# A change to a kernel

A Trainium2 kernel in Tile for eight cores. Each change is traced through the code before it is run; then its result is given, and at the end why.

## The inputs

From the reference program:

~~~python
kernel_name = 'mk_adj_preln_d1_adj_512_b7adfb'
_drawn_inputs = setup_float32
def setup_float32(seed: int = 0):
    np.random.seed(seed)
    _w = jnp.asarray
    def _rec_inputs():
        import jax
        import jax.numpy as jnp
        _gk = jax.random.key(0)
        x = -0.0002928 + 1 * jax.random.normal(jax.random.fold_in(_gk, 1), (2708, 512), jnp.float32)
        _a = jax.random.bernoulli(jax.random.fold_in(_gk, 2), 0.0118168, (2708, 2708))
        _a = jnp.logical_or(_a, jnp.swapaxes(_a, -1, -2))
        _a = jnp.logical_or(_a, jnp.eye(2708, dtype=bool))
        _af = _a.astype(jnp.float32)
        _af = _af * jax.random.uniform(jax.random.fold_in(_gk, 3), (2708, 2708), jnp.float32, 0.05, 1)
        adj = _af
        return x, adj
    x, adj = _rec_inputs()
    def _L0_gnn_setup():
        import jax, jax.numpy as jnp
        import numpy as np
        N, NFEAT, NHID = (8192, 512, 1024)
        def _gc(x, adj, W, b):
            return adj @ (x @ W) + b
        key = jax.random.key(0)
        ks = jax.random.split(key, 8)
        def glorot(k, shape):
            bound = 1.0 / np.sqrt(shape[0])
            return jax.random.uniform(k, shape, jnp.float32, -bound, bound)
        return {'x': jax.random.normal(ks[0], (N, NFEAT), jnp.float32), 'adj': jax.random.uniform(ks[1], (N, N), jnp.float32), 'W1': glorot(ks[2], (NFEAT, NHID)), 'b1': glorot(ks[3], (NHID,)), 'W2': glorot(ks[4], (NHID, NHID)), 'b2': glorot(ks[5], (NHID,)), 'W3': glorot(ks[6], (NHID, NFEAT)), 'b3': glorot(ks[7], (NFEAT,))}
    _L0_gnn_all = _L0_gnn_setup()
    _L0_gnn_in = {k: v for k, v in _L0_gnn_all.items() if k in ('W1', 'b1', 'W2', 'b2', 'W3', 'b3', )}
    del _L0_gnn_all
    return {
        "x": x,
        "adj": adj,
        "L0_gnn_W1": _L0_gnn_in["W1"],
        "L0_gnn_b1": _L0_gnn_in["b1"],
        "L0_gnn_W2": _L0_gnn_in["W2"],
        "L0_gnn_b2": _L0_gnn_in["b2"],
        "L0_gnn_W3": _L0_gnn_in["W3"],
        "L0_gnn_b3": _L0_gnn_in["b3"],
    }
def setup_float32(seed=0):
    import zlib
    import numpy as np
    out = dict(_drawn_inputs(seed))
    spreads = {}
    factors = {'L0_gnn_b1': 29.652, 'L0_gnn_b2': 200.0, 'L0_gnn_b3': 200.0}
    for name, (base, spread) in spreads.items():
        noise = np.random.default_rng([zlib.crc32(name.encode()), seed]).standard_normal(out[name].shape)
        drawn = base * np.exp(spread * noise) if base else spread * noise
        out[name] = jnp.asarray(drawn.astype(out[name].dtype))
    for name, factor in factors.items():
        out[name] = (out[name] * factor).astype(out[name].dtype)
    return out
def setup_inputs():
    return {k: jnp.asarray(v).astype(jnp.bfloat16) for k, v in setup_float32(0).items()}
~~~

## The kernel

This version passes the check below.

~~~python
from concourse import bass, mybir
from concourse.libnrt import PhysicalAddress
from concourse.masks import make_identity
from concourse.replica_groups import get_dma_mask_from_physical, logical_to_physical_core_id
F32 = mybir.dt.float32
BF = mybir.dt.bfloat16
ACT = mybir.ActivationFunctionType
ALU = mybir.AluOpType
ET = mybir.EngineType
N = 2708
D = 512
H = 1024
R = 8
S = 339
CW = 84
CLAST = N - CW
ROWS = 256 + CW
def input_shard_spec():
    return {}
def kernel(tc, ins, outs):
    nc = tc.nc
    x, adj = ins["x"], ins["adj"]
    W1, W2, W3 = ins["L0_gnn_W1"], ins["L0_gnn_W2"], ins["L0_gnn_W3"]
    b1, b2, b3 = ins["L0_gnn_b1"], ins["L0_gnn_b2"], ins["L0_gnn_b3"]
    out = outs[0]
    groups = [list(range(R))]
    from contextlib import ExitStack
    with ExitStack() as es:
        big = es.enter_context(tc.sbuf_pool(name="big", bufs=1))
        esA = es.enter_context(ExitStack())
        ps = es.enter_context(tc.psum_pool(name="ps", bufs=4))
        pst = es.enter_context(tc.psum_pool(name="pst", bufs=4))
        hbg = big.tile([128, R, D], BF, name="hbg")
        hcg = big.tile([112, 6, D], BF, name="hcg")
        y2g = [big.tile([128, R, 2, 256], BF, name=f"y2g{c}") for c in range(4)]
        y2gc = [big.tile([112, 6, 256], BF, name=f"y2gc{c}") for c in range(4)]
        y3g = big.tile([128, R, 2, D], BF, name="y3g")
        y3gc = big.tile([112, 6, D], BF, name="y3gc")
        og = [big.tile([128 if t < 2 else CW, R, D], BF, name=f"og{t}") for t in range(3)]
        ident = big.tile([128, 128], BF, name="ident")
        adjT = big.tile([128, 16, ROWS], BF, name="adjT")
        adjTc = big.tile([112, 6, ROWS], BF, name="adjTc")
        w1 = big.tile([128, 4, H], BF, name="w1")
        w2 = big.tile([128, 8, H], BF, name="w2")
        bb = big.tile([16, 128], BF, name="bb")
        bT = big.tile([128, 16], F32, name="bT")
        xo = big.tile([128, 3, D], BF, name="xo")
        z1T = big.tile([128, 4, ROWS], BF, name="z1T")
        h1T = big.tile([128, 8, ROWS], BF, name="h1T")
        h2T = big.tile([128, 8, ROWS], BF, name="h2T")
        pa = esA.enter_context(tc.sbuf_pool(name="pa", bufs=1))
        st = esA.enter_context(tc.sbuf_pool(name="st", bufs=6))
        spans = [(0, 1), (1, 2), (2, 4), (4, 6), (6, 8)]
        adjn = [pa.tile([128, 3, min(S * b + 1, N) - S * a], BF, name=f"adjn{a}") for a, b in spans]
        chunk_of = {r: (t, a) for t, (a, b) in zip(adjn, spans) for r in range(a, b)}
        adjc = pa.tile([128, 3, 6, 112], BF, name="adjc")
        eps = big.tile([128, 1], F32, name="eps")
        nc.vector.memset(eps[:], 1e-5)
        scr = big.tile([128, 1], F32, name="scr")
        make_identity(nc, ident[:])
        warm = big.tile([128, 512], BF, name="warm")
        nc.vector.memset(warm[:], 0.0)
        with tc.collective(replica_groups=groups, sems=16,
                           shared_outs=[t[:] for t in (hbg, hcg, *y2g, *y2gc, y3g, y3gc, *og)]) as cc:
            sems = iter(cc.sems)
            def gather(dst, src, pattern, **sizes):
                sem = next(sems)
                inc = cc.remote_dma_broadcast_einops(dst, src, remote_sem=sem, repeat=pattern, sizes=sizes or None)
                cc.wait_inc(sem, inc, acquire=[dst])
            xt = [pa.tile([128, 2, D], BF, name=f"xt{j}") for j in range(4)]
            def load_x(j):
                src = x[S * 2 * j:S * (2 * j + 2), :] if j < 3 else x[N - 2 * S:N, :]
                q = 0 if j < 3 else 8 * S - N
                nc.sync.dma_start(out=xt[j][:], in_=src.rearrange("(r q) f -> q r f", q=S)[q:q + 128])
            def load_adj(eng, rA, rC, j):
                a, b = spans[j]
                c0, c1 = S * a, min(S * b + 1, N)
                eng.dma_start(out=adjn[j][:, 0:2, :],
                              in_=adj[bass.ds(rA, 256), c0:c1].rearrange("(t p) f -> p t f", p=128))
                eng.dma_start(out=adjn[j][0:CW, 2, :], in_=adj[bass.ds(rC, CW), c0:c1])
            def row_regs(eng):
                pid = eng.partition_id()
                return pid == 0, eng.snap(pid * S), nc.s_assert_within(pid * S + 256 - ((pid + 1) // 8) * 5, 0, CLAST)
            load_x(0)
            load_x(1)
            own_root, rA, rC = row_regs(nc.scalar)
            nc.scalar.activation(scr[:], eps[:], ACT.Sqrt)
            load_adj(nc.scalar, rA, rC, 0)
            is_root, rowA, rowC = row_regs(nc.sync)
            load_adj(nc.sync, rowA, rowC, 1)
            nc.sync.dma_start(out=xo[:, 1, :], in_=x[bass.ds(rowA + 128, 128), :])
            nc.sync.dma_start(out=xo[0:CW, 2, :], in_=x[bass.ds(rowC, CW), :])
            load_x(2)
            load_adj(nc.sync, rowA, rowC, 2)
            load_x(3)
            load_adj(nc.sync, rowA, rowC, 3)
            load_adj(nc.sync, rowA, rowC, 4)
            nc.sync.dma_start(out=bb[0:8, :], in_=b1.rearrange("(m p) -> m p", p=128))
            nc.sync.dma_start(out=bb[8:16, :], in_=b2.rearrange("(m p) -> m p", p=128))
            def pack(r):
                c0 = S * r + 256 if r < 7 else CLAST
                ch, a = chunk_of[r]
                for ti in range(3):
                    n = 128 if ti < 2 else CW
                    nc.gpsimd.tensor_copy(adjc[0:n, ti, :, r * 14:(r + 1) * 14],
                                          ch[0:n, ti, c0 - S * a:c0 - S * a + CW].rearrange("i (p t) -> i t p", t=6))
            def pack_zeros():
                for ti in range(3):
                    n = 128 if ti < 2 else CW
                    nc.gpsimd.memset(adjc[0:n, ti, 5, 13:13 + 14 * 6 + 1:14], 0.0)
                    nc.gpsimd.memset(adjc[0:n, ti, 0:5, 98:99], 0.0)
            class Norm:
                def __init__(self, dst, src, p, n):
                    self.dst, self.src, self.p, self.n, self.raws = dst, src, p, n, {}
                    self.mv = st.tile([128, n, 2], F32, name=f"mv{n}")
                    self.rs = st.tile([128, n], F32, name=f"rs{n}")
                    self.nb = st.tile([128, n], F32, name=f"nb{n}")
                def raw(self, t):
                    p = self.p
                    self.raws[t] = st.tile([128, 6], F32, name="raw")
                    nc.vector.bn_stats(self.raws[t][0:p, :], self.src[0:p, t, :])
                def agg(self, t):
                    p = self.p
                    nc.vector.bn_aggr(self.mv[0:p, t, :], self.raws[t][0:p, :])
                def root(self):
                    p = self.p
                    nc.scalar.activation(self.rs[0:p, :], self.mv[0:p, :, 1], ACT.Sqrt, bias=eps[0:p, :])
                def recip(self):
                    p = self.p
                    nc.vector.reciprocal(self.rs[0:p, :], self.rs[0:p, :])
                def shift(self):
                    p = self.p
                    nc.vector.scalar_tensor_tensor(self.nb[0:p, :], self.mv[0:p, :, 0], -1.0, self.rs[0:p, :],
                                                   ALU.mult, ALU.mult)
                def apply(self, t):
                    p = self.p
                    nc.scalar.activation(self.dst[0:p, t, :], self.src[0:p, t, :], ACT.Relu,
                                         bias=self.nb[0:p, t:t + 1], scale=self.rs[0:p, t:t + 1])
            RT = ((0, 128), (128, 128), (256, CW))
            def evac(dst, src, on_act):
                if on_act:
                    nc.scalar.copy(dst, src)
                else:
                    nc.vector.tensor_copy(dst, src)
            def transposes_ab(r, on_act):
                ch, a = chunk_of[r]
                pt = pst.tile([128, 2, ROWS], BF, name="pt")
                for t in range(2):
                    c0 = S * (r - a) + 128 * t
                    for ti, (r0, n) in enumerate(RT):
                        nc.tensor.transpose(pt[:, t, r0:r0 + n], ch[0:n, ti, c0:c0 + 128], ident[0:n, 0:n])
                evac(adjT[:, 2 * r:2 * r + 2, :], pt[:], on_act)
            def transposes_c(k, on_act):
                pt = pst.tile([128, 2, ROWS], BF, name="pt")
                for t in range(2):
                    for ti, (r0, n) in enumerate(RT):
                        nc.tensor.transpose(pt[0:112, t, r0:r0 + n], adjc[0:n, ti, k + t, :], ident[0:n, 0:n])
                evac(adjTc[:, k:k + 2, :], pt[0:112, :, :], on_act)
            with tc.manual_schedule(engines={ET.PE, ET.DVE, ET.Activation, ET.Pool}):
                for i in range(9):
                    pw = pst.tile([128, 512], F32, name="pt")
                    nc.tensor.matmul(pw[:], warm[:, 0:128], warm[:], start=True, stop=True)
                acc = [ps.tile([128, ROWS], F32, name="acc") for m in range(4)]
                def s1(m, hb, p, at, first, last):
                    nc.tensor.matmul(acc[m][:], hb[0:p, m * 128:(m + 1) * 128], at, start=first, stop=last)
                h0 = [pa.tile([128, 2, D], BF, name=f"h0{j}") for j in range(4)]
                nm = [Norm(h0[j], xt[j], 128, 2) for j in range(4)]
                hol = pa.tile([128, 2, D], BF, name="hol")
                nb_ = Norm(hol[:, 0:1, :], xo[:, 1:2, :], 128, 1)
                nc_ = Norm(hol[:, 1:2, :], xo[:, 2:3, :], CW, 1)
                def s1a(r):
                    for m in range(4):
                        s1(m, h0[r // 2][:, r % 2, :], 128, adjT[:, 2 * r, :], r == 0, False)
                def keep_warm(n):
                    for i in range(n):
                        nc.tensor.matmul(acc[i % 4][:], warm[:, 0:128], warm[:, 0:ROWS], start=False, stop=False)
                D_, A_ = False, True
                def keep_warm(n):
                    for i in range(n):
                        nc.tensor.matmul(acc[i % 4][:], warm[:, 0:128], warm[:, 0:ROWS], start=False, stop=False)
                V_, A_ = False, True
                nm[0].raw(0)
                nm[0].raw(1)
                nm[0].agg(0)
                nm[0].agg(1)
                nm[0].root()
                nm[1].raw(0)
                nm[0].recip()
                nm[1].raw(1)
                nm[0].shift()
                nm[0].apply(0)
                transposes_ab(0, V_)
                transposes_ab(1, V_)
                pw = pst.tile([128, 512], F32, name="pt")
                for i in range(3):
                    nc.tensor.matmul(pw[:], warm[:, 0:128], warm[:], start=True, stop=True)
                s1a(0)
                nm[0].apply(1)
                nm[1].agg(0)
                nm[1].agg(1)
                nm[1].root()
                s1a(1)
                nb_.raw(0)
                nb_.agg(0)
                nb_.root()
                nm[1].recip()
                nm[1].shift()
                nm[1].apply(0)
                nm[2].raw(0)
                nb_.recip()
                nm[2].raw(1)
                nb_.shift()
                nm[2].agg(0)
                nm[2].agg(1)
                nm[1].apply(1)
                nm[2].root()
                nb_.apply(0)
                pack(0)
                pack(1)
                keep_warm(6)
                transposes_ab(2, V_)
                nm[2].recip()
                transposes_ab(3, V_)
                nm[2].shift()
                s1a(2)
                pack(2)
                gather(hbg[:], hol[:, 0, :], "R p f -> S p R f")
                nm[2].apply(0)
                nm[2].apply(1)
                nm[3].raw(0)
                nm[3].raw(1)
                nm[3].agg(0)
                nm[3].agg(1)
                nm[3].root()
                s1a(3)
                transposes_ab(4, V_)
                nm[3].recip()
                transposes_ab(5, V_)
                nm[3].shift()
                s1a(4)
                nm[3].apply(0)
                nm[3].apply(1)
                nc_.raw(0)
                nc_.agg(0)
                nc_.root()
                pack(3)
                transposes_ab(6, V_)
                nc_.recip()
                s1a(5)
                transposes_ab(7, V_)
                nc_.shift()
                nc_.apply(0)
                for r in range(4, 8):
                    pack(r)
                pack_zeros()
                gather(hcg[:], hol[0:CW, 1, :], "R (p t) f -> S (R p) t f", t=6)
                s1a(6)
                s1a(7)
                transposes_c(0, V_)
                transposes_c(2, A_)
                transposes_c(4, V_)
                nc.scalar.dma_start(out=w1[:], in_=W1.rearrange("(k p) n -> p k n", p=128))
                nc.scalar.dma_start(out=w2[:], in_=W2.rearrange("(k p) n -> p k n", p=128))
                for r in range(8):
                    for m in range(4):
                        s1(m, hbg[:, r, :], 128, adjT[:, 2 * r + 1, :], False, False)
                pb = pst.tile([128, 16], BF, name="pt")
                nc.tensor.transpose(pb[:], bb[:], ident[0:16, 0:16])
                nc.vector.tensor_copy(bT[:], pb[:])
                for m in range(4):
                    for t in range(6):
                        s1(m, hcg[:, t, :], 112, adjTc[:, t, :], False, t == 5)
                    if m % 2:
                        nc.scalar.copy(z1T[:, m, :], acc[m][:])
                    else:
                        nc.vector.tensor_copy(z1T[:, m, :], acc[m][:])
                def h1(m, ks, pm):
                    for k in ks:
                        nc.tensor.matmul(pm[:], w1[:, k, m * 128:(m + 1) * 128], z1T[:, k, :], start=k == 0, stop=k == 3)
                def h1_relu(m, pm):
                    if m % 2:
                        nc.vector.tensor_scalar(h1T[:, m, :], pm[:], bT[:, m:m + 1], 0.0, ALU.add, ALU.max)
                    else:
                        nc.scalar.activation(h1T[:, m, :], pm[:], ACT.Relu, bias=bT[:, m:m + 1])
                pms = [pst.tile([128, ROWS], F32, name="pt") for m in range(4)]
                for m in range(4):
                    h1(m, range(3), pms[m])
                for m in range(4):
                    h1(m, (3,), pms[m])
                    h1_relu(m, pms[m])
                for m in range(4, 8):
                    pm = ps.tile([128, ROWS], F32, name="acc")
                    h1(m, range(4), pm)
                    h1_relu(m, pm)
                esA.close()
                pb_ = es.enter_context(tc.sbuf_pool(name="pb", bufs=1, reuse_waits="tile"))
                w3 = pb_.tile([128, 8, D], BF, name="w3")
                b3b = pb_.tile([128, D], BF, name="b3b")
                xb = pb_.tile([128, 3, D], F32, name="xb")
                y2l = [pb_.tile([128, 3, 256], BF, name=f"y2l{c}") for c in range(4)]
                y3l = pb_.tile([128, 3, D], BF, name="y3l")
                yTp = es.enter_context(tc.sbuf_pool(name="yTp", bufs=2, reuse_waits="tile"))
                nc.scalar.dma_start(out=w3[:], in_=W3.rearrange("(k p) n -> p k n", p=128))
                nc.scalar.dma_start(out=b3b[:], in_=b3[:].unsqueeze(0).to_broadcast([128, D]))
                nc.scalar.dma_start(out=xo[:, 0, :], in_=x[bass.ds(rA, 128), :])
                def turn(dst, src, width):
                    pt = pst.tile([128, width], BF, name="pt")
                    for m in range(width // 128):
                        nc.tensor.transpose(pt[0:CW, m * 128:(m + 1) * 128], src[:, m, :], ident[:])
                    nc.vector.tensor_copy(dst, pt[0:CW, :])
                for c in range(4):
                    yT = yTp.tile([128, 2, CW], BF, name="yT")
                    pmA = pst.tile([128, 256], F32, name="pt")
                    pmB = pst.tile([128, 256], F32, name="pt")
                    pmC = pst.tile([128, 2, CW], F32, name="pt")
                    def y2_rows(pm, r0, ks):
                        for k in ks:
                            nc.tensor.matmul(pm[:], h1T[:, k, r0:r0 + 128], w2[:, k, c * 256:(c + 1) * 256],
                                             start=k == 0, stop=k == 7)
                    y2_rows(pmA, 0, range(7 if c == 0 else 0))
                    for m in range(2):
                        for k in range(8):
                            nc.tensor.matmul(pmC[:, m, :], w2[:, k, c * 256 + m * 128:c * 256 + (m + 1) * 128],
                                             h1T[:, k, 256:ROWS], start=k == 0, stop=k == 7)
                    nc.scalar.copy(yT[:], pmC[:])
                    y2_rows(pmA, 0, range(7 if c == 0 else 0, 8))
                    if c == 0:
                        y2_rows(pmB, 128, range(4))
                    nc.vector.tensor_copy(y2l[c][:, 0, :], pmA[:])
                    turn(y2l[c][0:CW, 2, :], yT, 256)
                    gather(y2gc[c][:], y2l[c][0:CW, 2, :], "R (p t) f -> S (R p) t f", t=6)
                    y2_rows(pmB, 128, range(4 if c == 0 else 0, 8))
                    nc.vector.tensor_copy(y2l[c][:, 1, :], pmB[:])
                    gather(y2g[c][:], y2l[c][:, 0:2, :], "R p t f -> S p R t f")
                def layer2(c0, c1):
                    for m in range(8):
                        c, f = m // 2, (m % 2) * 128
                        pm = ps.tile([128, c1 - c0], F32, name="acc")
                        for k in range(16):
                            nc.tensor.matmul(pm[:], y2g[c][:, k // 2, k % 2, f:f + 128], adjT[:, k, c0:c1],
                                             start=k == 0, stop=False)
                        for k in range(6):
                            nc.tensor.matmul(pm[:], y2gc[c][:, k, f:f + 128], adjTc[:, k, c0:c1],
                                             start=False, stop=k == 5)
                        nc.scalar.activation(h2T[:, m, c0:c1], pm[:], ACT.Relu, bias=bT[:, 8 + m:9 + m])
                def y3(ti):
                    r0, n = RT[ti]
                    pm = pst.tile([128, D], F32, name="pt")
                    for k in range(8):
                        nc.tensor.matmul(pm[0:n, :], h2T[:, k, r0:r0 + n], w3[:, k, :], start=k == 0, stop=k == 7)
                    nc.vector.tensor_copy(y3l[0:n, ti, :], pm[0:n, :])
                layer2(0, 256)
                y3(0)
                y3(1)
                gather(y3g[:], y3l[:, 0:2, :], "R p t f -> S p R t f")
                layer2(256, ROWS)
                pm = ps.tile([128, 4, CW], F32, name="acc")
                for m in range(4):
                    for k in range(8):
                        nc.tensor.matmul(pm[:, m, :], w3[:, k, m * 128:(m + 1) * 128], h2T[:, k, 256:ROWS],
                                         start=k == 0, stop=k == 7)
                y3T = pb_.tile([128, 4, CW], BF, name="y3T")
                nc.scalar.copy(y3T[:], pm[:])
                for ti, (r0, n) in enumerate(RT):
                    nc.gpsimd.tensor_tensor(xb[0:n, ti, :], xo[0:n, ti, :], b3b[0:n, :], ALU.add)
                po = [pst.tile([128, D], F32, name="pt") for _ in range(1)]
                def o_mm(pm, ti, ks, f0, f1):
                    r0, n = RT[ti]
                    for k in ks:
                        at, y = (adjT[:, k, r0:r0 + n], y3g[:, k // 2, k % 2, f0:f1]) if k < 16 else \
                            (adjTc[:, k - 16, r0:r0 + n], y3gc[:, k - 16, f0:f1])
                        nc.tensor.matmul(pm[0:n, 0:f1 - f0], at, y, start=k == 0, stop=k == 21)
                def o_add(pm, ti, f0, f1):
                    n = RT[ti][1]
                    nc.vector.tensor_tensor(og[ti][0:n, 0, f0:f1], pm[0:n, 0:f1 - f0], xb[0:n, ti, f0:f1], ALU.add)
                pcT = [ps.tile([128, CW], F32, name="acc") for _ in range(4)]
                def oT_mm(ks):
                    for k in ks:
                        for m in range(4):
                            at, y = (adjT[:, k, 256:ROWS], y3g[:, k // 2, k % 2, m * 128:(m + 1) * 128]) if k < 16 else \
                                (adjTc[:, k - 16, 256:ROWS], y3gc[:, k - 16, m * 128:(m + 1) * 128])
                            nc.tensor.matmul(pcT[m][:], y, at, start=k == 0, stop=k == 21)
                o_mm(po[0], 0, range(4), 0, D)
                turn(y3l[0:CW, 2, :], y3T, D)
                gather(y3gc[:], y3l[0:CW, 2, :], "R (p t) f -> S (R p) t f", t=6)
                o_mm(po[0], 0, range(4, 16), 0, D)
                oT_mm(range(8))
                o_mm(po[0], 0, range(16, 22), 0, D)
                o_add(po[0], 0, 0, D)
                oT_mm(range(8, 22))
                oT = pb_.tile([128, 4, CW], BF, name="oT")
                for m in range(4):
                    evac(oT[:, m, :], pcT[m][:], m % 2 == 1)
                pbh = pst.tile([128, 256], F32, name="pt")
                o_mm(pbh, 1, range(8), 0, 256)
                pt = pst.tile([128, D], BF, name="pt")
                for m in range(4):
                    nc.tensor.transpose(pt[0:CW, m * 128:(m + 1) * 128], oT[:, m, :], ident[:])
                o_add(pt, 2, 0, D)
                o_mm(pbh, 1, range(8, 22), 0, 256)
                o_add(pbh, 1, 0, 256)
                pbh = pst.tile([128, 256], F32, name="pt")
                o_mm(pbh, 1, range(22), 256, D)
                o_add(pbh, 1, 256, D)
                pieces = [(0, 0, D), (2, 0, D), (1, 0, 256), (1, 256, D)]
                osem = [next(sems) for _ in pieces]
                for arm in tc.SwitchCoreId([ET.Pool]):
                    rank = arm.logical % R
                    root = logical_to_physical_core_id(arm.logical - rank, arm.node_id_4)
                    pa_root = PhysicalAddress.from_phys(root, node_id=arm.node_id_4)
                    if rank == 0:
                        inc = sum(get_dma_mask_from_physical(
                            logical_to_physical_core_id(arm.logical + r, arm.node_id_4), root).bit_count()
                            for r in range(1, R))
                        for (ti, f0, f1), sem in zip(pieces, osem):
                            cc.wait_inc(sem, inc, acquire=[og[ti][:, 1:R, f0:f1]])
                    else:
                        for (ti, f0, f1), sem in zip(pieces, osem):
                            cc.remote_dma(og[ti][:, rank, f0:f1], og[ti][:, 0, f0:f1], remote_sem=sem,
                                          pid=pa_root.pnc, routing_id=pa_root.rid,
                                          dma_engine_mask=get_dma_mask_from_physical(arm.pa.phys, root))
                for ti, f0, f1 in pieces:
                    q = 128 * ti
                    n = 128 if ti < 2 else S - 256
                    nc.scalar.dma_start(out=out[q:q + n, f0:f1], in_=og[ti][0:n, 0, f0:f1], cond=own_root)
                    if ti < 2:
                        q0 = 8 * S - N
                        nc.sync.dma_start(out=out[S - q0:N, f0:f1].rearrange("(r q) f -> q r f", q=S)[q0 + q:q0 + q + n],
                                          in_=og[ti][:, 1:R, f0:f1], cond=is_root)
                    else:
                        nc.sync.dma_start(out=out[S:S * 7, f0:f1].rearrange("(r q) f -> q r f", q=S)[q:q + n],
                                          in_=og[ti][0:n, 1:7, f0:f1], cond=is_root)
                        nc.sync.dma_start(out=out[CLAST + 5:N, f0:f1], in_=og[ti][5:CW, 7, f0:f1], cond=is_root)
~~~

## The check

Each version is built for the chip and then run in the instruction-level simulator with its race detector on. The run must end, and the outputs must be finite and agree with the reference within bounds. A version can fail by a data race, a semaphore race, a deadlock, NaN or inf, wrong values, a read of memory that it has not written, or a refusal by the build. The simulator fills memory that was never written with NaN and refuses most reads of bytes that still belong to an earlier tile. Tile gives a tile its slot at its first write; tiles of one tag take their slots in the order in which the code first writes them, while other ready work may be reordered; a deadlock over slots is found when the kernel is built.

## Change 1, to the kernel above

~~~diff
--- before.py
+++ after.py
@@ -89,11 +89,11 @@
             is_root, rowA, rowC = row_regs(nc.sync)
             load_adj(nc.sync, rowA, rowC, 1)
             nc.sync.dma_start(out=xo[:, 1, :], in_=x[bass.ds(rowA + 128, 128), :])
-            nc.sync.dma_start(out=xo[0:CW, 2, :], in_=x[bass.ds(rowC, CW), :])
+            load_adj(nc.sync, rowA, rowC, 2)
             load_x(2)
-            load_adj(nc.sync, rowA, rowC, 2)
             load_x(3)
             load_adj(nc.sync, rowA, rowC, 3)
+            nc.sync.dma_start(out=xo[0:CW, 2, :], in_=x[bass.ds(rowC, CW), :])
             load_adj(nc.sync, rowA, rowC, 4)
             nc.sync.dma_start(out=bb[0:8, :], in_=b1.rearrange("(m p) -> m p", p=128))
             nc.sync.dma_start(out=bb[8:16, :], in_=b2.rearrange("(m p) -> m p", p=128))
@@ -171,13 +171,6 @@
                 def s1a(r):
                     for m in range(4):
                         s1(m, h0[r // 2][:, r % 2, :], 128, adjT[:, 2 * r, :], r == 0, False)
-                def keep_warm(n):
-                    for i in range(n):
-                        nc.tensor.matmul(acc[i % 4][:], warm[:, 0:128], warm[:, 0:ROWS], start=False, stop=False)
-                D_, A_ = False, True
-                def keep_warm(n):
-                    for i in range(n):
-                        nc.tensor.matmul(acc[i % 4][:], warm[:, 0:128], warm[:, 0:ROWS], start=False, stop=False)
                 V_, A_ = False, True
                 nm[0].raw(0)
                 nm[0].raw(1)
@@ -206,47 +199,46 @@
                 nm[1].recip()
                 nm[1].shift()
                 nm[1].apply(0)
+                nb_.recip()
+                transposes_ab(2, V_)
+                transposes_ab(3, V_)
+                nb_.shift()
+                s1a(2)
+                s1a(3)
+                nm[1].apply(1)
                 nm[2].raw(0)
-                nb_.recip()
                 nm[2].raw(1)
-                nb_.shift()
                 nm[2].agg(0)
                 nm[2].agg(1)
-                nm[1].apply(1)
+                nb_.apply(0)
                 nm[2].root()
-                nb_.apply(0)
                 pack(0)
                 pack(1)
-                keep_warm(6)
-                transposes_ab(2, V_)
-                nm[2].recip()
-                transposes_ab(3, V_)
-                nm[2].shift()
-                s1a(2)
                 pack(2)
                 gather(hbg[:], hol[:, 0, :], "R p f -> S p R f")
+                nm[3].raw(0)
+                nm[2].recip()
+                transposes_ab(4, V_)
+                nm[2].shift()
                 nm[2].apply(0)
-                nm[2].apply(1)
-                nm[3].raw(0)
                 nm[3].raw(1)
                 nm[3].agg(0)
                 nm[3].agg(1)
+                transposes_ab(5, V_)
+                s1a(4)
+                nm[2].apply(1)
                 nm[3].root()
-                s1a(3)
-                transposes_ab(4, V_)
                 nm[3].recip()
-                transposes_ab(5, V_)
+                transposes_ab(6, V_)
                 nm[3].shift()
-                s1a(4)
+                s1a(5)
                 nm[3].apply(0)
                 nm[3].apply(1)
                 nc_.raw(0)
                 nc_.agg(0)
                 nc_.root()
                 pack(3)
-                transposes_ab(6, V_)
                 nc_.recip()
-                s1a(5)
                 transposes_ab(7, V_)
                 nc_.shift()
                 nc_.apply(0)
~~~

### Trace

1. The hunks in order.
   - Sync loads: `load_adj(nc.sync, rowA, rowC, 2)` moves ahead of `load_x(2)`, and the `xo[0:CW, 2, :]` load moves behind `load_adj(..., 3)`. Touched: `adjn[2]`, `xt[2]`, `xo`.
   - Both `keep_warm` definitions and `D_` are deleted; `V_, A_` stays.
   - The body between `nm[1].apply(0)` and `nc_.apply(0)` is reordered, and `keep_warm(6)` is removed. Touched: `h0`, `adjT`, `acc`, and the tags `raw` (6 slots) and `pt` (4 banks).

2. Sync loads. Does a moved load leave a reader ahead of its data? All of them are traced before the `manual_schedule` block, so every reader there follows them in the code and gets its dependency. `transposes_ab(2)` and `(3)` read `adjn[2]` (span 2 to 4), which now loads earlier. `nc_.raw(0)` reads `xo[0:CW, 2, :]`, still loaded before the block. The targets are first-use tiles, so no load waits on compute. This closes.

3. `keep_warm`. Is any name or PSUM state lost? The only printed call was `keep_warm(6)`, and `D_` has no other use. The removed matmuls added zero products into `acc[0..3]` with `start=False`. The group start remains in `s1a(0)`, through `r == 0`, and the stop remains at `t == 5` in the `hcg` loop. The accumulated value is unaffected.

4. Tag `raw`. Can a seventh allocation wait on a later instruction? First writes run nm0.0, nm0.1, nm1.0, nm1.1, nb_, nm2.0 (sixth), nm2.1 (seventh). The seventh reuses nm0.0, whose `agg(0)` is far above. The eighth, nm3.0, reuses nm0.1. nm3.1 and nc_ reuse the nm1 slots, and both nm1 aggs precede `nm[1].root()`. No cycle.

5. Tag `pt`. The transposes still run in order 2, 3, 4, 5, 6, 7, each followed by its own `evac` on DVE. A slot is freed by an evacuation already above in the code. `transposes_ab(2)` and `(3)` sit between `nb_.recip()` and `nb_.shift()`, whose inputs come from above. No engine waits on something placed below it.

6. Operands of `s1a`, trip by trip. It reads `h0[r // 2][:, r % 2, :]` and `adjT[:, 2 * r, :]`.
   - r=0: `h0[0][:,0,:]`, written by `nm[0].apply(0)` above it.
   - r=1: `h0[0][:,1,:]`, written by `nm[0].apply(1)`, above `s1a(1)`.
   - r=2: `h0[1][:,0,:]`, written by `nm[1].apply(0)`, above; `adjT[:,4,:]` comes from `transposes_ab(2)`.
   - r=3: `h0[1][:,1,:]`. Its only writer is `nm[1].apply(1)`. The new lines read `s1a(2)`, `s1a(3)`, `nm[1].apply(1)`, so the writer stands after the reader.

7. Does anything else put data in `h0[1][:,1,:]` first? `h0` is four separate tiles from `pa` with `bufs=1`, named `h00` to `h03`. `nm[1].apply(0)` writes only `dst[0:p, 0, :]`. There is no memset of `h0`; the load goes to `xt[1]`, not `h0[1]`. In the old order `nm[1].apply(1)` preceded `s1a(3)`, so the data was there. Could the tracked dependency put the write first? Dependencies follow program order: a read traced first followed by a write gives a write-after-read edge, which makes `apply(1)` wait for the matmuls. The wrong order is thus enforced, not raced.

8. The consequence by hand. For m=0 the stationary operand is `h0[1][0:128, 1, 0:128]`, bytes that no instruction has written. `pa` opens after `big` and no earlier pool gave up its space, so no earlier tile's contents lie there either; the simulator's fill is NaN. `s1a(3)` would add that into `acc[0..3]`, and from there it would run through `z1T` to everything downstream.

9. Remaining places. `s1a(4)` reads `h0[2][:,0,:]`, after `nm[2].apply(0)`. `s1a(5)` reads `h0[2][:,1,:]`, after `nm[2].apply(1)`. `s1a(6)` and `s1a(7)` follow both nm3 applies. `nm[2].apply(0)` follows `nm[2].shift()`. `gather(hbg...)` reads `hol[:, 0, :]`, with `nb_.apply(0)` above it. `nm[3].apply(0)` follows root, recip and shift. These hold.

10. Weighing. One fault is found and it is certain on every schedule: `s1a(3)` reads the second half of `h0[1]` before `nm[1].apply(1)` has written it. No race, because the write is ordered behind the read, and no cycle, because all waits point upward. The forecast is a read of never-written memory at the `s1a(3)` matmuls; NaN in the accumulators is the symptom that would follow from it.

Verdict before the run: it reads memory that it has not written, or goes out of bounds (chance of passing: 3 in 100).

### Result

The version read memory that it had not written, or went out of bounds.

~~~text
concourse.bass_interp.WorkerFailure: Worker process crashed during simulation: 1 (exit code 1), 2 (exit code 1), 3 (exit code 1), 4 (exit code 1), 5 (exit code 1), 6 (exit code 1), 7 (exit code 1), 8 (exit code 1)
Worker 1 raised RuntimeError: Attempt to read data for sbuf tensor h01_259 (id: 46) accessed memory that's uninitialized
(The other workers' errors are in this exception's `raised`, and on stderr.)
~~~

## Trying a fix

Steps 6 to 8 found this fault. The message's `h01_259` is the tile named `h01`, that is `h0[1]`, whose half `[:, 1, :]` `s1a(3)` reads before `nm[1].apply(1)`. Worker 1 names it; workers 2 to 8 are listed as crashed without their texts.

~~~diff
--- before.py
+++ after.py
@@ -205,6 +205,6 @@
                 nb_.shift()
                 s1a(2)
+                nm[1].apply(1)
                 s1a(3)
-                nm[1].apply(1)
                 nm[2].raw(0)
                 nm[2].raw(1)
~~~

The writer of `h0[1][:, 1, :]` now stands above `s1a(3)`, so the matmuls wait for it. `nm[1].apply(1)` needs only `xt[1]` and the results of `nm[1].recip()` and `nm[1].shift()`, all above, so no waiting cycle arises. No tile or slot is added: tag `raw` keeps its ten first writes over 6 slots. The other applies precede their `s1a` readers. A hidden second fault is the remaining risk, and it looks small. Chance of passing: 95 in 100.

The patched version passed the check.

The run confirms that the patched version passes the whole check, so no second fault that the check sees was hidden there; it was not run on a chip. The patch cures the fault. It gives up only the place of `s1a(3)` ahead of `nm[1].apply(1)`, an order that could not be kept, and leaves the other hunks in force. They passed together, so none is proven alone.

## Why change 1 failed

Dependencies follow traced order: a reader waits only for writes that stand above it, and a write below it is ordered behind it. Before the change, `nm[1].apply(1)` stood above `s1a(3)`, which gave the matmuls their producer edge. A chip would be harmed too (not run): the same order would multiply leftover SBUF bytes into `acc[0]` to `acc[3]` in place of the normalised rows.

The trace in hindsight. Step 6 decided it, and step 7 excluded another writer and turned the edge into a write after a read. Recounted, the `raw` order in step 4 holds. Step 5 is inexact in one clause: the `pw` tiles share the `pt` tag and are never evacuated, so their slots are freed once their own matmuls are done; those also stand above, so the step's conclusion holds. Step 8's NaN path is not what stopped the run: the simulator refused the read itself, as step 10 forecast. The failing version reached simulation, so the build found no slot deadlock, which agrees with steps 4 and 5; its run ended at the read and so did not test the closures of steps 2, 3 and 9 in full. The patched version, which differs from it only in the order of these two lines, passed and supports them.

To carry over. When a reordering changes the order of reads and writes of a tile, list for each affected read the calls that write the bytes it reads, part by part, and check that every byte has its writer above the read.
